# A change to a kernel

A Trainium2 kernel in raw Bass. Each change is traced through the code before it is run; then its result is given, and at the end why.

## The inputs

From the reference program:

~~~python
kernel_name = 'mk_prb_d1_jaxref_r8_fab4a4'
_drawn_inputs = setup_inputs
def setup_inputs(seed: int=0):
    np.random.seed(seed)
    _w = jnp.asarray
    def _L0_attn_setup():
        import jax, jax.numpy as jnp
        import numpy as np
        EPS = 1e-08
        GROUPS = 128
        def log_g(x):
            return jnp.where(x >= 0, jnp.log(jax.nn.relu(x) + 0.5 + EPS), -jax.nn.softplus(-x) + EPS)
        def grouped_linear(x, W):
            B, S, D = x.shape
            G = W.shape[0]
            xg = x.reshape(B, S, G, D // G)
            y = jnp.einsum('bsgi,goi->bsgo', xg, W)
            return y.reshape(B, S, -1)
        def parallel_scan_log(log_coeffs, log_values):
            a_star = jnp.cumsum(log_coeffs + EPS, axis=1)
            log_h0_plus_b_star = jax.lax.cumlogsumexp(log_values - a_star, axis=1)
            return jnp.exp(a_star + log_h0_plus_b_star)
        key = jax.random.key(seed)
        k_x, k_f, k_i, k_h = jax.random.split(key, 4)
        B, S, D, H = (4, 1024, 128, 128)
        din_g, dout_g = (D // GROUPS, H // GROUPS)
        fan_in = din_g
        bound = 1.0 / np.sqrt(fan_in)
        x_t = jax.random.normal(k_x, (B, S, D), dtype=jnp.float32)
        Wf = jax.random.uniform(k_f, (GROUPS, dout_g, din_g), jnp.float32, -bound, bound)
        Wi = jax.random.uniform(k_i, (GROUPS, dout_g, din_g), jnp.float32, -bound, bound)
        Wh = jax.random.uniform(k_h, (GROUPS, dout_g, din_g), jnp.float32, -bound, bound)
        return {'x_t': x_t, 'Wf': Wf, 'Wi': Wi, 'Wh': Wh}
    _L0_attn_in = _L0_attn_setup()
    def _L0_ffn_setup():
        import jax, jax.numpy as jnp
        import numpy as np
        TOP_K = 2
        key = jax.random.key(seed)
        ks = jax.random.split(key, 5)
        B, T, D, F, E = (4, 256, 128, 512, 8)
        s = 0.02
        return {'x': jax.random.normal(ks[0], (B, T, D), jnp.float32), 'gate_w': jax.random.normal(ks[1], (D, E), jnp.float32) * s, 'w1': jax.random.normal(ks[2], (E, D, F), jnp.float32) * s, 'w3': jax.random.normal(ks[3], (E, D, F), jnp.float32) * s, 'w2': jax.random.normal(ks[4], (E, F, D), jnp.float32) * s}
    _L0_ffn_in = _L0_ffn_setup()
    _d = {'L0_attn_x_t': _L0_attn_in['x_t'], 'L0_attn_Wf': _L0_attn_in['Wf'], 'L0_attn_Wi': _L0_attn_in['Wi'], 'L0_attn_Wh': _L0_attn_in['Wh'], 'L0_ffn_gate_w': _L0_ffn_in['gate_w'], 'L0_ffn_w1': _L0_ffn_in['w1'], 'L0_ffn_w3': _L0_ffn_in['w3'], 'L0_ffn_w2': _L0_ffn_in['w2']}
    _x0 = _d['L0_attn_x_t']
    _d['L0_attn_x_t'] = jax.random.normal(jax.random.fold_in(jax.random.key(seed), 1), (8, 256, 128), dtype=_x0.dtype)
    del _x0
    return _d
def setup_inputs(seed=0):
    import zlib
    import numpy as np
    out = dict(_drawn_inputs(seed))
    spreads = {}
    factors = {'L0_ffn_gate_w': 8.0,
     'L0_ffn_w1': 8.0,
     'L0_ffn_w3': 8.0,
     'L0_ffn_w2': 8.0,
     'L0_attn_Wf': 6.197,
     'L0_attn_Wi': 5.353}
    for name, (base, spread) in spreads.items():
        noise = np.random.default_rng([zlib.crc32(name.encode()), seed]).standard_normal(out[name].shape)
        drawn = base * np.exp(spread * noise) if base else spread * noise
        out[name] = jnp.asarray(drawn.astype(out[name].dtype))
    for name, factor in factors.items():
        out[name] = (out[name] * factor).astype(out[name].dtype)
    return out
~~~

## The kernel

This version passes the check below. Parts that the changes do not touch are left out, as marked.

~~~python
import math
from contextlib import ExitStack
import concourse.bass as bass
from concourse import mybir
ALU = mybir.AluOpType
ACT = mybir.ActivationFunctionType
AX = mybir.AxisListType
F32 = mybir.dt.float32
F16 = mybir.dt.float16
BF16 = mybir.dt.bfloat16
I32 = mybir.dt.int32
P = 128
TOP_K = 2
LN_EPS = 1e-5
EPS = 1e-8
LOOP = 4
MASKED = -3.0e38
ROUND = 1.5 * 2 ** 23
TINY = 2.0 ** -60
WARM_LOOP = 8
WARM_START = 12
WIDE = 16
WARM_CHOICE = (8, 2)
WARM_INVERSE = 28
WARM_BLOCKS = 24
def bcast(ap, pattern, offset=0):
    return bass.AP(ap.tensor, ap.offset + offset, [list(ap.ap[0])] + pattern)
def mixed_layer(nc, x, Wf, Wi, Wh, gate_w, w1, w3, w2, out):
    B, S, D = x.shape
    E, _, F = w1.shape
    T = B * S
    NT = T // P
    FC = F // P
    NSET = TOP_K * NT
    NB = T * TOP_K // P + E - 1
    assert D == P and T <= 2 ** 11 and 2 * LOOP < NB and S == 2 * P
    ROW = D + TOP_K
    GROUP = 8
    NG = NSET // GROUP
    AHEAD = 16
    EARLY = 10
    HOME = 4
    PARTS = [(q, q * NT // 4, NT // 4) for q in range(3)] + [(3, 3 * NT // 4, NT // 8), (3, 7 * NT // 8, NT // 8)]
    SETS = 4
    FIRST_SETS = 2
    POOL_TILES = 10
    x_rows = x.rearrange("b (p h) d -> p b h d", p=P)
    out_rows = out.rearrange("b (p h) d -> p b h d", p=P)
    xn_rows = nc.dram_tensor("xn_rows", [1 + T, ROW], F32).ap()
    y_rows = nc.dram_tensor("y_rows", [(TOP_K * NT + NB) * P, D], F32).ap()
    with ExitStack() as ctx:
        def sb(name, shape, dt=F32):
            return ctx.enter_context(nc.sbuf_tensor(name, shape, dt))
        def sem(name):
            return ctx.enter_context(nc.semaphore(name))
        w13_sb = sb("w13_sb", [P, SETS, 2, F])
        y_back_sb = sb("y_back_sb", [P, TOP_K * T])
        w2_sb = sb("w2_sb", [P, E * F])
        gate_sb = sb("gate_sb", [P, E])
        gate_mid = sb("gate_mid", [P, E])
        means = sb("means", [P, P])
        gru_cols = sb("gru_cols", [P, 3])
        half_wh = sb("half_wh", [P, 1])
        twice_wh = sb("twice_wh", [P, 1])
        tiny = sb("tiny", [P, 1])
        quarter = sb("quarter", [P, 1])
        half = sb("half", [P, 1])
        ident = sb("ident", [P, P])
        before = sb("before", [P, P], BF16)
        ones = sb("ones", [P, 2 * P], BF16)
        expert_worth = sb("expert_worth", [P, E])
        rounder = sb("rounder", [P, E])
        block_at = sb("block_at", [P, 1])
        row_up = sb("row_up", [P, P, GROUP], F16)
        row_no = sb("row_no", [P, P, GROUP], F16)
        block_no_of = sb("block_no_of", [P, NB, GROUP], F16)
        token_no1 = sb("token_no1", [P, NSET], F16)
        dump_row = sb("dump_row", [P, NB])
        keep_going = sb("keep_going", [P, E, NT])
        xs = sb("xs", [P, NT, D])
        xn = sb("xn", [P, NT, ROW])
        stats = sb("stats", [P, NT, 6])
        moments = sb("moments", [P, NT, 2])
        var = sb("var", [P, NT])
        root = sb("root", [P, NT])
        newton = sb("newton", [P, NT])
        rstd = sb("rstd", [P, NT])
        shift = sb("shift", [P, NT])
        masked = sb("masked", [P, NT, E])
        best_worth = sb("best_worth", [P, NT])
        is_choice = sb("is_choice", [P, TOP_K, NT, E], BF16)
        top_logit = sb("top_logit", [P, NT])
        gap = sb("gap", [P, NT])
        first_block = sb("first_block", [P, E + 1])
        tile_base = sb("tile_base", [P, E, NT])
        slot_block = sb("slot_block", [P, NSET], F16)
        slot_row = sb("slot_row", [P, NSET], F16)
        in_row = sb("in_row", [P, NG, P, GROUP], F16)
        in_block = sb("in_block", [P, NG, NB, GROUP], F16)
        second = sb("second", [P, NB])
        is_first = sb("is_first", [P, NB])
        empty = sb("empty", [P, NB])
        dest_a = sb("dest_a", [P, NB])
        second1 = sb("second1", [P, NB])
        any1 = sb("any1", [P, NB])
        zero_row = sb("zero_row", [1, ROW])
        index = sb("index", [P, NB, 2], I32)
        passed = sb("passed", [P, E])
        buffer_no = sb("buffer_no", [1, HOME])
        turns = sb("turns", [1, HOME])
        home_at = sb("home_at", [1, HOME], I32)
        expert_at = sb("expert_at", [1, NB], I32)
        expert_no = sb("expert_no", [1, NB], I32)
        xnT = sb("xnT", [P, T])
        f_part = sb("f_part", [P, T])
        i_part = sb("i_part", [P, T])
        xT = sb("xT", [P, T])
        turn1, turn2, relu2, lift, value_seq, keep_seq, time_seq = (
            sb(f"{what}_seq", [P, S]) for what in ("turn1", "turn2", "relu2", "lift", "value", "keep", "time"))
        h_seq = sb("h_seq", [P, B, S])
        def halves(seq):
            return seq[:, :].rearrange("d (h p) -> d h p", h=2)
        def by_tile(seq):
            return seq.rearrange("d (p h) -> d h p", h=2)
        xg = sb("xg", [P, AHEAD, ROW])
        first_share = sb("first_share", [P, LOOP])
        xgT = sb("xgT", [P, 2, P])
        silu = sb("silu", [P, 2, F])
        hT = sb("hT", [P, 2, F])
        slot_share = sb("slot_share", [P, AHEAD])
        yb = sb("yb", [P, HOME, D])
        y_back_at = [y_back_sb[:, k * T:(k + 1) * T].rearrange("p (t d) -> p t d", d=D) for k in range(TOP_K)]
        bank = [ctx.enter_context(nc.psum_tensor(f"bank{n}", [P, 512], F32)) for n in range(8)]
        gate_ps, up_ps = bank[0:2], bank[2:4]
        xgT_ps = bank[5][:, 0:P]
        h_ps = bank[0:4]
        y_ps = [bank[4][:, 0:P], bank[6][:, 0:P]]
        logits_ps, earlier_ps, total_ps = (bank[n][:, 0:NT * E] for n in (4, 5, 6))
        first_ps, second_ps = bank[7][:, 0:NB], bank[5][:, 0:NB]
        def spare(n, at, *shape):
            ap, dims = bank[n][:, at:at + math.prod(shape)], "abc"[:len(shape)]
            if len(shape) == 1:
                return ap
            return ap.rearrange(f"p ({' '.join(dims)}) -> p {' '.join(dims)}", **dict(zip(dims, shape)))
        expert_ps = bank[4][0:1, 0:NB]
        ONE = NT * E
        gate_mean = spare(5, ONE, E)
        hits, worth, next_logit = spare(4, ONE, NT, E), spare(4, 2 * ONE, NT, E), spare(4, 3 * ONE, NT)
        run_add, count, count_up = spare(6, ONE, E, NT), spare(6, 2 * ONE, E), spare(6, 2 * ONE + E, E)
        place_in, place_of = spare(5, 2 * ONE, NT, E), spare(5, 3 * ONE, NT, E)
        picked, place = spare(7, 2 * ONE, TOP_K, NT, E), spare(6, 3 * ONE, NSET)
        x_in = [sem(f"x_in{q}") for q in range(4)]
        cols_in = sem("cols_in")
        gate_in = sem("gate_in")
        w2_in = sem("w2_in")
        w13_in = [sem(f"w13_in{n}") for n in range(SETS)]
        row_up_ready = sem("row_up_ready")
        numbers_ready = sem("numbers_ready")
        ones_ready = sem("ones_ready")
        consts_zero = sem("consts_zero")
        consts_ready = sem("consts_ready")
        wh_ready = sem("wh_ready")
        stats_ready = sem("stats_ready")
        moments_ready = sem("moments_ready")
        var_ready = sem("var_ready")
        root_ready = sem("root_ready")
        rstd_step = sem("rstd_step")
        xT_ps_ready = sem("xT_ps_ready")
        xT_ready = sem("xT_ready")
        gate_mean_ready = sem("gate_mean_ready")
        gate_mid_ready = sem("gate_mid_ready")
        xn_by_pool = sem("xn_by_pool")
        xn_by_act = sem("xn_by_act")
        xn_stored = sem("xn_stored")
        zero_row_ready = sem("zero_row_ready")
        xnT_ps_ready = sem("xnT_ps_ready")
        xnT_by_dve = sem("xnT_by_dve")
        logits_ready = sem("logits_ready")
        routing_step = sem("routing_step")
        choice_ready = sem("choice_ready")
        totals_ready = sem("totals_ready")
        earlier_ready = sem("earlier_ready")
        place_step = sem("place_step")
        base_step = sem("base_step")
        slot_ready = sem("slot_ready")
        gap_step = sem("gap_step")
        gap_ready = sem("gap_ready")
        share_ready = sem("share_ready")
        slot_share_step = sem("slot_share_step")
        slot_share_ready = sem("slot_share_ready")
        in_row_ready = sem("in_row_ready")
        in_block_ready = sem("in_block_ready")
        inverse_ready = sem("inverse_ready")
        second_inverse_ready = sem("second_inverse_ready")
        second1_ready = sem("second1_ready")
        index_step = sem("index_step")
        index_ready = sem("index_ready")
        expert_step = sem("expert_step")
        buffer_no_ready = sem("buffer_no_ready")
        turns_step = sem("turns_step")
        home_ready = sem("home_ready")
        expert_ready = sem("expert_ready")
        open_ready = sem("open_ready")
        log_ready = sem("log_ready")
        cand_ready = sem("cand_ready")
        sure_step = sem("sure_step")
        diff_ready = sem("diff_ready")
        turn1_ready = sem("turn1_ready")
        update_ready = sem("update_ready")
        mix_ready = sem("mix_ready")
        value_ready = sem("value_ready")
        h_seq_ready = sem("h_seq_ready")
        with_x_ready = sem("with_x_ready")
        h_ps_ready = sem("h_ps_ready")
        gathered = [sem(f"gathered{j}") for j in range(AHEAD)]
        xgT_ps_ready = sem("xgT_ps_ready")
        xgT_ready = sem("xgT_ready")
        gate_done = sem("gate_done")
        up_done = sem("up_done")
        silu_ready = sem("silu_ready")
        hT_ready = sem("hT_ready")
        y_ps_ready = sem("y_ps_ready")
        yb_ready = sem("yb_ready")
        scattered = [sem(f"scattered{j}") for j in range(HOME)]
        y_back = [[sem(f"y_back{k}_{w}") for w in range(len(PARTS))] for k in range(TOP_K)]
        first_added = sem("first_added")
        out_ready = sem("out_ready")
        out_stored = sem("out_stored")
        block = ctx.enter_context(nc.Block())
        QT = NT // 4
        HT = NT // 2
        NCONST = 13
        def need(eng, what, c):
            if c >= 0:
                eng.wait_ge(what, c + 1)
        def landed(eng, what, c):
            if c >= 0:
                eng.wait_ge(what[c % len(what)], 16 * (c // len(what) + 1))
        FIRST = 2
        def beside(c, phase):
            at = c - FIRST - phase
            return at // LOOP if 0 <= at < B * LOOP and at % LOOP == 0 else None
        def in_pairs(tile, q):
            return tile[:, q * QT:(q + 1) * QT, :].rearrange("p (b h) d -> p b h d", h=2)
        def x_load(eng, q):
            eng.dma_start(in_pairs(xs, q), x_rows[:, 2 * q:2 * q + 2]).then_inc(x_in[q], 16)
        def y_load(eng, k, w):
            _, at, size = PARTS[w]
            rows = y_rows[k * T:(k + 1) * T, :].rearrange("(p t) d -> p t d", p=P)
            eng.dma_start(y_back_at[k][:, at:at + size, :], rows[:, at:at + size, :]).then_inc(y_back[k][w], 16)
        def flat(tile):
            return tile.rearrange("p t e -> p (t e)")
        @block.sync
        def _(sp):
            x_load(sp, 0)
            sp.dma_start(gate_sb[:, :], gate_w).then_inc(gate_in, 16)
            x_load(sp, 2)
            for n, src in enumerate((Wf, Wi, Wh)):
                sp.dma_start(gru_cols[:, n:n + 1], src.rearrange("g o i -> g (o i)")).then_inc(cols_in, 16)
            for g in range(4):
                experts = slice(2 * g, 2 * g + 2)
                sp.dma_start(w2_sb[:, 2 * g * F:(2 * g + 2) * F].rearrange("p (e c d) -> p e c d", e=2, c=FC),
                             w2[experts].rearrange("e (c p) d -> p e c d", p=P)).then_inc(w2_in, 16)
            def experts_of(first, count):
                regs = [sp.alloc_register(f"expert{first + n}") for n in range(count)]
                sp.reg_load(regs, expert_no[0:1, bass.ds(first, count)])
                return [sp.snap(reg, donate=True, min_val=0, max_val=E - 1) for reg in regs]
            def weights_in(c, expert):
                need(sp, up_done, c - SETS)
                for m, w in enumerate((w1, w3)):
                    sp.dma_start(w13_sb[:, c % SETS, m, :], w[bass.ds(expert, 1)].rearrange("e p f -> p (e f)")
                                 ).then_inc(w13_in[c % SETS], 16)
            sp.wait_ge(zero_row_ready, 1)
            sp.dma_start(xn_rows[0:1, :], zero_row[:, :]).then_inc(xn_stored, 16)
            sp.wait_ge(expert_ready, 1)
            for c in range(0, NB, LOOP):
                for n, expert in enumerate(experts_of(c, min(LOOP, NB - c))):
                    if c + n == FIRST_SETS:
                        landed(sp, gathered, 0)
                    weights_in(c + n, expert)
            sp.wait_ge(home_ready, 1)
            homes = [sp.value_load(home_at[0:1, j:j + 1], min_val=16, max_val=16 * (NB // HOME + 1))
                     for j in range(HOME)]
            for j in range(HOME):
                sp.wait_ge(scattered[j], homes[j])
            for w in range(len(PARTS)):
                for k in range(TOP_K):
                    y_load(sp, k, w)
            for n, (_, at, size) in enumerate(PARTS):
                sp.wait_ge(out_ready, n + 1)
                sp.dma_start(out_rows[:, at // 2:(at + size) // 2],
                             y_back_at[0][:, at:at + size, :].rearrange("p (b h) d -> p b h d", h=2)
                             ).then_inc(out_stored, 16)
            for b in range(NB - HOME, NB):
                landed(sp, scattered, b)
            sp.wait_ge(out_stored, 16 * len(PARTS))
        @block.gpsimd
        def _(pool):
            nc.gpsimd.memset(ones[:, :], 1.0 / P).then_inc(ones_ready, 1)
            nc.gpsimd.memset(ident[:, :], 0.0).then_inc(consts_zero, 1)
            nc.gpsimd.memset(before[:, :], 1.0 / P).then_inc(consts_zero, 1)
            nc.gpsimd.memset(keep_going[:, :, :], 1.0).then_inc(consts_zero, 1)
            nc.gpsimd.memset(means[:, :], 1.0 / P).then_inc(consts_ready, 1)
            pool.wait_ge(consts_zero, 3)
            nc.gpsimd.affine_select(out=ident[:, :], in_=ident[:, :], compare_op=ALU.not_equal, fill=1.0,
                                    base=0, pattern=[[-1, P]], channel_multiplier=1).then_inc(consts_ready, 1)
            nc.gpsimd.affine_select(out=before[:, :], in_=before[:, :], compare_op=ALU.is_gt, fill=0.0,
                                    base=0, pattern=[[1, P]], channel_multiplier=-1).then_inc(consts_ready, 1)
            nc.gpsimd.iota(block_at[:, :], [[0, 1]], base=0, channel_multiplier=1,
                           allow_small_or_imprecise_dtypes=True).then_inc(consts_ready, 1)
            nc.gpsimd.memset(keep_going[:, :, 0:1], 0.0).then_inc(consts_ready, 1)
            nc.gpsimd.memset(first_block[:, 0:1], 0.0).then_inc(consts_ready, 1)
# ... lines 313 to 315 left out
            nc.gpsimd.memset(half[:, :], 0.5 * (1.0 + EPS)).then_inc(consts_ready, 1)
            for tile, pattern, start, per_partition in (
                    (expert_worth[:, :], [[-1, E]], E, 0), (token_no1[:, :], [[0, TOP_K], [1, NT]], 1, NT),
                    (dump_row[:, :], [[P, NB]], TOP_K * T + 1, 1)):
                nc.gpsimd.iota(tile, pattern, base=start, channel_multiplier=per_partition,
                               allow_small_or_imprecise_dtypes=True).then_inc(consts_ready, 1)
            nc.gpsimd.memset(zero_row[:, :], 0.0).then_inc(zero_row_ready, 1)
            nc.gpsimd.iota(block_no_of[:, :, :], [[1, NB], [0, GROUP]], base=0, channel_multiplier=0,
                           allow_small_or_imprecise_dtypes=True).then_inc(numbers_ready, 1)
            nc.gpsimd.iota(row_up[:, :, :], [[2, P], [0, GROUP]], base=1 - P, channel_multiplier=0,
                           allow_small_or_imprecise_dtypes=True).then_inc(row_up_ready, 1)
            pool.wait_ge(row_up_ready, 1)
            nc.gpsimd.tensor_scalar(row_no[:, :, :], row_up[:, :, :], 1.0 / (2 * P), None, ALU.mult
# ... lines 329 to 333 left out
            nc.gpsimd.iota(buffer_no[:, :], [[-1, HOME]], base=HOME - 1, channel_multiplier=0,
                           allow_small_or_imprecise_dtypes=True).then_inc(buffer_no_ready, 1)
            pool.wait_ge(buffer_no_ready, 1)
            nc.gpsimd.tensor_scalar(buffer_no[:, :], buffer_no[:, :], 1.0 / HOME, -(HOME - 1) / (2 * HOME), ALU.mult,
                                    ALU.add).then_inc(buffer_no_ready, 1)
            pool.wait_ge(cols_in, 48)
            nc.gpsimd.tensor_scalar(half_wh[:, :], gru_cols[:, 2:3], 0.5, None, ALU.mult).then_inc(wh_ready, 1)
            nc.gpsimd.tensor_scalar(twice_wh[:, :], gru_cols[:, 2:3], 2.0, None, ALU.mult).then_inc(wh_ready, 1)
            def gather(b):
                j = b % AHEAD
                need(pool, xgT_ps_ready, b - AHEAD)
                need(pool, slot_share_ready, b - AHEAD)
                nc.gpsimd.indirect_dma_start(
                    xg[:, j, :], None, xn_rows, bass.IndirectOffsetOnAxis(ap=index[:, b, 0:1], axis=0)
                ).then_inc(gathered[j], 16)
            def scatter(b):
                need(pool, yb_ready, b)
                nc.gpsimd.indirect_dma_start(
                    y_rows, bass.IndirectOffsetOnAxis(ap=index[:, b, 1:2], axis=0), yb[:, b % HOME, :], None
                ).then_inc(scattered[b % HOME], 16)
# ... lines 354 to 366 left out
        def _(act):
# ... lines 368 to 370 left out
            def turned_raw(q):
                act.wait_ge(xT_ps_ready, q + 1)
                nc.scalar.activation(xT[:, q * QT * P:(q + 1) * QT * P], bank[q][:, :], ACT.Copy).then_inc(xT_ready, 1)
            def std_of(h):
                act.wait_ge(var_ready, h + 1)
                nc.scalar.activation(root[:, h * HT:(h + 1) * HT], var[:, h * HT:(h + 1) * HT], ACT.Sqrt
                                     ).then_inc(root_ready, 1)
# ... lines 378 to 396 left out
            for q in range(4):
                act.wait_ge(xnT_ps_ready, q + 1)
                for n, part in enumerate((f_part, i_part)):
                    nc.scalar.activation(part[:, q * QT * P:(q + 1) * QT * P], bank[q][:, :], ACT.Sigmoid,
                                         scale=gru_cols[:, n:n + 1]).then_inc(open_ready, 1)
                if q == 0:
# ... lines 403 to 412 left out
            def candidate(r):
                act.wait_ge(wh_ready, 2)
                act.wait_ge(xnT_by_dve, 4)
                need(act, mix_ready, r - 1)
                seq = bass.ds(r * S, S)
                nc.scalar.activation(turn2[:, :], xnT[:, seq], ACT.Tanh, scale=half_wh[:, :]).then_inc(cand_ready, 1)
                nc.scalar.activation(relu2[:, :], xnT[:, seq], ACT.Relu, scale=twice_wh[:, :]).then_inc(cand_ready, 1)
            def update_gate(r):
                need(act, diff_ready, r)
                need(act, h_seq_ready, r - 1)
                nc.scalar.activation(turn1[:, :], f_part[:, bass.ds(r * S, S)], ACT.Tanh, scale=0.5
                                     ).then_inc(turn1_ready, 1)
                act.wait_ge(turn1_ready, r + 1)
                nc.scalar.activation(lift[:, :], turn1[:, :], ACT.Identity, bias=quarter[:, :], scale=0.25
                                     ).then_inc(update_ready, 1)
                nc.scalar.activation(by_tile(keep_seq[:, :]), halves(turn1), ACT.Identity, bias=half[:, :],
                                     scale=-0.5 * (1.0 + EPS)).then_inc(update_ready, 1)
            def turned_x(c):
                need(act, xgT_ps_ready, c)
                need(act, up_done, c - 2)
                nc.scalar.activation(xgT[:, c % 2, :], xgT_ps, ACT.Copy).then_inc(xgT_ready, 1)
            def gate(c):
                need(act, gate_done, c)
                need(act, hT_ready, c - 2)
                nc.scalar.activation(silu[:, c % 2, :], gate_ps[c % 2][:, :], ACT.Silu).then_inc(silu_ready, 1)
            def act_block(c):
                if 0 < c < NB - 1:
                    turned_x(c + 1)
                gate(c)
                if beside(c, 0) is not None:
                    candidate(beside(c, 0))
                if beside(c, 2) is not None:
                    update_gate(beside(c, 2))
# ... lines 446 to 448 left out
        def _(dve):
            def stats_of(h):
                for t in range(h * HT, (h + 1) * HT):
                    if t % QT == 0:
                        dve.wait_ge(x_in[t // QT], 16)
                    if t == QT:
                        dve.wait_ge(gate_in, 16)
                        dve.wait_ge(gate_mean_ready, 1)
                        nc.vector.tensor_tensor(gate_mid[:, :], gate_sb[:, :], gate_mean, ALU.subtract
                                                ).then_inc(gate_mid_ready, 1)
                    nc.vector.bn_stats(stats[:, t, :], xs[:, t, :]).then_inc(stats_ready, 1)
            def moments_of(h):
                for t in range(h * HT, (h + 1) * HT):
                    dve.wait_ge(stats_ready, t + 1)
                    nc.vector.bn_aggr(moments[:, t, :], stats[:, t, :]).then_inc(moments_ready, 1)
                dve.wait_ge(moments_ready, (h + 1) * HT)
                nc.vector.tensor_scalar(var[:, h * HT:(h + 1) * HT], moments[:, h * HT:(h + 1) * HT, 1], LN_EPS,
                                        None, ALU.add).then_inc(var_ready, 1)
            def inverse_std():
                dve.wait_ge(root_ready, 2)
# ... lines 469 to 475 left out
                nc.vector.scalar_tensor_tensor(out=rstd[:, :], in0=newton[:, :], scalar=1.5, in1=rstd[:, :],
                                               op0=ALU.add, op1=ALU.mult).then_inc(rstd_step, 1)
                dve.wait_ge(rstd_step, 4)
                nc.vector.scalar_tensor_tensor(out=shift[:, :], in0=moments[:, :, 0], scalar=-1.0, in1=rstd[:, :],
                                               op0=ALU.mult, op1=ALU.mult).then_inc(rstd_step, 1)
            def turned(q):
                nc.vector.tensor_copy(xnT[:, q * QT * P:(q + 1) * QT * P], bank[q][:, :]).then_inc(xnT_by_dve, 1)
            stats_of(0)
            moments_of(0)
# ... lines 485 to 490 left out
            for k, logits, top in ((0, logits_ps.rearrange("p (t e) -> p t e", e=E), top_logit[:, :]),
# ... lines 492 to 504 left out
                if k == 0:
                    dve.wait_ge(choice_ready, 1)
                    nc.vector.scalar_tensor_tensor(out=flat(masked[:, :, :]), in0=flat(is_choice[:, 0, :, :]),
                                                   scalar=MASKED, in1=logits_ps, op0=ALU.mult,
                                                   op1=ALU.add).then_inc(routing_step, 1)
                    dve.wait_ge(routing_step, 5)
            nc.vector.tensor_tensor(gap[:, :], next_logit, top_logit[:, :], ALU.subtract).then_inc(gap_step, 1)
# ... lines 512 to 514 left out
            dve.wait_ge(totals_ready, 1)
            nc.vector.tensor_reduce(count, totals, AX.X, ALU.add).then_inc(place_step, 1)
            nc.vector.tensor_copy(run_add[:, :, 1:NT], totals[:, :, 0:NT - 1]).then_inc(base_step, 1)
            dve.wait_ge(place_step, 1)
            nc.vector.tensor_scalar(count_up, count, (P - 1) / (2 * P), ROUND, ALU.add, ALU.add
                                    ).then_inc(place_step, 1)
            dve.wait_ge(base_step, 2)
            nc.vector.tensor_tensor_scan(tile_base[:, :, :].rearrange("p e t -> p (e t)"),
                                         keep_going[:, :, :].rearrange("p e t -> p (e t)"),
                                         run_add.rearrange("p e t -> p (e t)"), 0.0, ALU.mult,
                                         ALU.add).then_inc(base_step, 1)
            dve.wait_ge(place_step, 2)
            nc.vector.tensor_tensor_scan(first_block[:, 1:E + 1], count_up, rounder[:, :], 0.0, ALU.add,
                                         ALU.subtract).then_inc(place_step, 1)
            dve.wait_ge(base_step, 3)
            dve.wait_ge(earlier_ready, 1)
            nc.vector.tensor_tensor(place_in, earlier_ps.rearrange("p (t e) -> p t e", e=E),
                                    tile_base[:, :, :].rearrange("p e t -> p t e"), ALU.add).then_inc(base_step, 1)
            dve.wait_ge(place_step, 3)
            dve.wait_ge(base_step, 4)
            nc.vector.tensor_tensor(place_of, place_in, bcast(first_block[:, 0:E], [[0, NT], [1, E]]),
                                    ALU.add).then_inc(place_step, 1)
            nc.vector.tensor_scalar(passed[:, :], first_block[:, 0:E], block_at[:, :], None, ALU.is_le
                                    ).then_inc(expert_step, 1)
            dve.wait_ge(place_step, 4)
            dve.wait_ge(choice_ready, 2)
            nc.vector.tensor_tensor(picked.rearrange("p k t e -> p k (t e)"),
                                    is_choice[:, :, :, :].rearrange("p k t e -> p k (t e)"),
                                    bcast(place_of, [[0, TOP_K], [1, NT * E]]), ALU.mult
                                    ).then_inc(place_step, 1)
            dve.wait_ge(place_step, 5)
            nc.vector.tensor_reduce(place.rearrange("p (k t) -> p k t", k=TOP_K), picked,
                                    AX.X, ALU.add).then_inc(place_step, 1)
            dve.wait_ge(place_step, 6)
            nc.vector.tensor_scalar(slot_block[:, :], place, ROUND, -ROUND, ALU.add, ALU.add
                                    ).then_inc(slot_ready, 1)
            dve.wait_ge(slot_ready, 1)
# ... lines 552 to 569 left out
            dve.wait_ge(inverse_ready, 1)
            nc.vector.tensor_tensor(index[:, :, 0], first_ps, second1[:, :], ALU.add).then_inc(index_ready, 1)
            nc.vector.tensor_tensor(any1[:, :], first_ps, second1[:, :], ALU.add).then_inc(index_step, 1)
            dve.wait_ge(open_ready, 8)
            turned(0)
# ... lines 575 to 582 left out
            nc.vector.scalar_tensor_tensor(out=dest_a[:, :], in0=any1[:, :], scalar=-1.0, in1=second[:, :],
                                           op0=ALU.add, op1=ALU.add).then_inc(index_step, 1)
            dve.wait_ge(index_step, 5)
            nc.vector.tensor_tensor(index[:, :, 1], dest_a[:, :], empty[:, :], ALU.add).then_inc(index_ready, 1)
            def shares_from(c):
                j, count = c % AHEAD, min(LOOP, NB - c)
                for n in range(count):
                    landed(dve, gathered, c + n)
                need(dve, yb_ready, c + count - 1 - AHEAD)
                nc.vector.tensor_tensor(first_share[:, 0:count], xg[:, j:j + count, D], is_first[:, c:c + count],
                                        ALU.mult).then_inc(slot_share_step, 1)
                dve.wait_ge(slot_share_step, c // LOOP + 1)
                nc.vector.tensor_tensor(slot_share[:, j:j + count], first_share[:, 0:count],
                                        xg[:, j:j + count, D + 1], ALU.max).then_inc(slot_share_ready, count)
            def turned_x(c):
                need(dve, xgT_ps_ready, c)
                nc.vector.tensor_copy(xgT[:, c % 2, :], xgT_ps).then_inc(xgT_ready, 1)
            def gated(c):
                need(dve, up_done, c)
                need(dve, silu_ready, c)
                need(dve, y_ps_ready, c - 2)
                nc.vector.tensor_tensor(hT[:, c % 2, :], silu[:, c % 2, :], up_ps[c % 2][:, :], ALU.mult
                                        ).then_inc(hT_ready, 1)
            def result(c):
                need(dve, y_ps_ready, c)
                landed(dve, scattered, c - HOME)
                need(dve, slot_share_ready, c)
                nc.vector.tensor_scalar(yb[:, c % HOME, :], y_ps[c % 2], slot_share[:, c % AHEAD:c % AHEAD + 1], None,
                                        ALU.mult).then_inc(yb_ready, 1)
            def sure(r, n):
                dve.wait_ge(log_ready, 2)
                seq, part = bass.ds(r * S, S), (f_part, i_part)[n]
                nc.vector.scalar_tensor_tensor(out=part[:, seq], in0=xnT[:, seq], scalar=gru_cols[:, n:n + 1],
                                               in1=part[:, seq], op0=ALU.mult, op1=ALU.min).then_inc(sure_step, 1)
            def difference(r):
                seq = bass.ds(r * S, S)
                dve.wait_ge(sure_step, 2 * r + 2)
                nc.vector.tensor_tensor(f_part[:, seq], i_part[:, seq], f_part[:, seq], ALU.subtract
                                        ).then_inc(diff_ready, 1)
            def mixed(r):
                dve.wait_ge(cand_ready, 2 * r + 2)
                nc.vector.scalar_tensor_tensor(out=value_seq[:, :], in0=turn2[:, :], scalar=2.0 * EPS,
                                               in1=relu2[:, :], op0=ALU.min, op1=ALU.add).then_inc(mix_ready, 1)
            def scanned(r):
                dve.wait_ge(mix_ready, r + 1)
                dve.wait_ge(update_ready, 2 * r + 2)
                nc.vector.scalar_tensor_tensor(out=by_tile(time_seq[:, :]), in0=halves(value_seq), scalar=1.0,
                                               in1=halves(lift), op0=ALU.add, op1=ALU.mult).then_inc(value_ready, 1)
                dve.wait_ge(value_ready, r + 1)
                nc.vector.tensor_tensor_scan(h_seq[:, r, :], keep_seq[:, :], time_seq[:, :], 0.0, ALU.mult, ALU.add
                                             ).then_inc(h_seq_ready, 1)
            def with_x(r):
                dve.wait_ge(h_seq_ready, r + 1)
                x_seq = xT[:, r * S:(r + 1) * S].rearrange("d (h p) -> d h p", h=2)
                nc.vector.tensor_tensor(x_seq, by_tile(h_seq[:, r, :]), x_seq, ALU.add).then_inc(with_x_ready, 1)
            def turns_needed():
                dve.wait_ge(buffer_no_ready, 2)
                nc.vector.scalar_tensor_tensor(out=turns[:, :], in0=bcast(first_block[0:1, E:E + 1], [[0, HOME]]),
                                               scalar=1.0 / HOME, in1=buffer_no[:, :], op0=ALU.mult, op1=ALU.add
                                               ).then_inc(turns_step, 1)
                dve.wait_ge(turns_step, 1)
                nc.vector.tensor_scalar(turns[:, :], turns[:, :], ROUND, -ROUND, ALU.add, ALU.add
                                        ).then_inc(turns_step, 1)
                dve.wait_ge(turns_step, 2)
                nc.vector.tensor_scalar(home_at[:, :], turns[:, :], 16.0, None, ALU.mult).then_inc(home_ready, 1)
            def dve_block(c):
                gated(c)
                if c % LOOP == 0:
                    shares_from(c)
                if c > 0:
                    result(c - 1)
                if beside(c, 0) is not None:
                    sure(beside(c, 0), 0)
                    sure(beside(c, 0), 1)
                if beside(c, 1) is not None:
                    difference(beside(c, 1))
                if beside(c, 2) is not None:
                    mixed(beside(c, 2))
                if beside(c, 3) is not None:
                    scanned(beside(c, 3))
                if beside(c, 5) is not None:
                    with_x(beside(c, 5))
                if c == FIRST + 1:
                    turns_needed()
            turned_x(0)
            turned(1)
            turned(3)
            turned_x(1)
            for c in range(NB):
                dve_block(c)
            result(NB - 1)
            for n, (q, at, size) in enumerate(PARTS):
                tiles = slice(at, at + size)
                with_h = h_ps[q].rearrange("p (t d) -> p t d", d=D)[:, at - q * QT:at - q * QT + size, :]
                dve.wait_ge(h_ps_ready, q + 1)
                for k in range(TOP_K):
                    dve.wait_ge(y_back[k][n], 16)
                    if k == 1:
                        dve.wait_ge(first_added, n + 1)
                    nc.vector.tensor_tensor(y_back_at[0][:, tiles, :], (with_h, y_back_at[0][:, tiles, :])[k],
                                            y_back_at[k][:, tiles, :], ALU.add
                                            ).then_inc(out_ready if k == 1 else first_added, 1)
        @block.tensor
        def _(pe):
            def stay_warm(count, idle_bank=7):
                def idle_product():
                    nc.tensor.matmul(bank[idle_bank][:, 0:2 * P], ones[:, 0:P], ones[:, :], start=True, stop=True)
                if count >= WARM_LOOP:
                    with pe.Fori(0, count // WARM_LOOP):
                        for _ in range(WARM_LOOP):
                            idle_product()
                for _ in range(count % WARM_LOOP):
                    idle_product()
            def turn_raw(q):
                pe.wait_ge(x_in[q], 16)
                for t in range(q * QT, (q + 1) * QT):
                    last = nc.tensor.transpose(bank[q][:, (t % QT) * P:(t % QT + 1) * P], xs[:, t, :], ident[:, :])
                last.then_inc(xT_ps_ready, 1)
            def logits_of(q):
                pe.wait_ge(xT_ready, q + 1)
                for t in range(q * QT, (q + 1) * QT):
                    last = nc.tensor.matmul(bank[4][:, t * E:(t + WIDE) * E], xT[:, t * P:(t + 1) * P],
                                            bcast(gate_mid[:, :], [[0, WIDE], [1, E]]), start=True, stop=True)
                return last
            def turn_xn(q):
                by_act, by_pool = min((q + 1) * QT, POOL_TILES), (q + 1) * QT - POOL_TILES
                pe.wait_ge(xn_by_act, by_act)
                if by_pool > 0:
                    pe.wait_ge(xn_by_pool, by_pool)
                for t in range(q * QT, (q + 1) * QT):
                    last = nc.tensor.transpose(bank[q][:, (t % QT) * P:(t % QT + 1) * P], xn[:, t, 0:D], ident[:, :])
                last.then_inc(xnT_ps_ready, 1)
            pe.wait_ge(ones_ready, 1)
            stay_warm(WARM_START)
            pe.wait_ge(consts_ready, NCONST)
            turn_raw(0)
            pe.wait_ge(gate_in, 16)
            nc.tensor.matmul(gate_mean, means[:, :], gate_sb[:, :], start=True, stop=True).then_inc(gate_mean_ready, 1)
            turn_raw(1)
            pe.wait_ge(gate_mid_ready, 1)
            logits_of(0)
            turn_raw(2)
            logits_of(1)
            turn_raw(3)
            logits_of(2)
            logits_of(3).then_inc(logits_ready, 1)
            for k in range(TOP_K):
                stay_warm(WARM_CHOICE[k])
                pe.wait_ge(choice_ready, k + 1)
                picks = flat(is_choice[:, k, :, :])
                total = nc.tensor.matmul(total_ps, ones[:, 0:P], picks, start=(k == 0), stop=(k == TOP_K - 1))
                earlier = nc.tensor.matmul(earlier_ps, before[:, :], picks, start=(k == 0), stop=(k == TOP_K - 1))
                if k == 0:
                    turn_xn(0)
# ... lines 737 to 742 left out
            for e in range(E):
                last = nc.tensor.matmul(expert_ps, passed[:, e:e + 1], ident[:, 0:NB], start=(e == 0), stop=(e == E - 1))
            last.then_inc(expert_step, 1)
            pe.wait_ge(place_step, 5)
            stay_warm(WARM_INVERSE, 5)
            pe.wait_ge(in_block_ready, 2)
            for n in range(NG):
                g = (n + NG // 2) % NG
                pe.wait_ge(in_row_ready, n + 1)
                for j in range(GROUP):
                    last = nc.tensor.matmul((first_ps, second_ps)[g >= NG // 2], in_row[:, g, :, j],
                                            bcast(in_block[:, g, :, :], [[GROUP, NB]], j),
                                            start=(n % 2 == 0 and j == 0), stop=(n % 2 == 1 and j == GROUP - 1))
                if n == NG // 2 - 1:
                    last.then_inc(second_inverse_ready, 1)
            last.then_inc(inverse_ready, 1)
            def weights_of(name, first, count):
                regs = [pe.alloc_register(f"{name}_at{n}") for n in range(count)]
                pe.reg_load(regs, expert_at[0:1, bass.ds(first, count)])
                return [pe.snap(reg, donate=True, min_val=0, max_val=(E - 1) * F) for reg in regs]
            def product(out_ps, c, m):
                for f in range(FC):
                    chunk = slice(f * P, (f + 1) * P)
                    last = nc.tensor.matmul(out_ps[:, chunk], w13_sb[:, c % SETS, m, chunk], xgT[:, c % 2, :],
                                            start=True, stop=True)
                return last
            def turn_x(c):
                landed(pe, gathered, c)
                need(pe, xgT_ready, c - 1)
                nc.tensor.transpose(xgT_ps, xg[:, c % AHEAD, 0:D], ident[:, :]).then_inc(xgT_ps_ready, 1)
            def up(c):
                pe.wait_ge(w13_in[c % SETS], 32 * (c // SETS + 1))
                need(pe, xgT_ready, c)
                need(pe, silu_ready, c - 2)
                need(pe, hT_ready, c - 2)
                if c < 2:
                    pe.wait_ge(xnT_by_dve, 2 * c + 1)
                product(gate_ps[c % 2], c, 0).then_inc(gate_done, 1)
                if c == 0:
                    turn_x(1)
                if c < 2:
                    pe.wait_ge(xnT_by_dve, 2 * c + 2)
                product(up_ps[c % 2], c, 1).then_inc(up_done, 1)
            def down(c, at):
                if c == 0:
                    pe.wait_ge(w2_in, 64)
                need(pe, hT_ready, c)
                need(pe, yb_ready, c - 2)
                for f in range(FC):
                    last = nc.tensor.matmul(y_ps[c % 2], hT[:, c % 2, f * P:(f + 1) * P],
                                            w2_sb[:, bass.ds(at + f * D, D)], start=(f == 0), stop=(f == FC - 1))
                last.then_inc(y_ps_ready, 1)
            def turn_seq(q):
                for t in range(q * QT, (q + 1) * QT):
                    last = nc.tensor.transpose(h_ps[q][:, (t % QT) * P:(t % QT + 1) * P], xT[:, t * P:(t + 1) * P],
                                               ident[:, :])
                last.then_inc(h_ps_ready, 1)
            def pe_block(c, weights_at):
                if 0 < c < NB - 1:
                    turn_x(c + 1)
                up(c)
                if c > 0:
                    down(c - 1, weights_at[c - 1])
            weights_at = []
            pe.wait_ge(expert_ready, 2)
            weights_at += weights_of("first", 0, LOOP + 2)
            stay_warm(WARM_BLOCKS, 6)
            pe.wait_ge(index_ready, 1)
            turn_x(0)
            for c in range(NB):
                if c >= LOOP and c % LOOP == 0 and len(weights_at) < NB:
                    at = len(weights_at)
                    weights_at += weights_of(f"from{at}", at, min(LOOP, NB - at))
                pe_block(c, weights_at)
            down(NB - 1, weights_at[NB - 1])
            pe.wait_ge(with_x_ready, B)
            for q in range(4):
                turn_seq(q)
_INS = ['L0_attn_x_t', 'L0_attn_Wf', 'L0_attn_Wi', 'L0_attn_Wh', 'L0_ffn_gate_w', 'L0_ffn_w1', 'L0_ffn_w3', 'L0_ffn_w2']
_OUTS = [((8, 256, 128), 'float32')]
def kernel(**inputs):
    import numpy as _np
    import concourse.bacc as _bacc
    from concourse import mybir as _mybir
    from concourse.bass_utils import run_bass_kernel_spmd as _run
    nc = _bacc.Bacc("TRN2", target_bir_lowering=False, num_devices=1)
    arrays, args = {}, []
    for name in _INS:
        a = _np.ascontiguousarray(inputs[name])
        arrays[f"in_{name}_dram"] = a
        args.append(nc.dram_tensor(f"in_{name}_dram", a.shape, _mybir.dt.from_np(a.dtype), kind="ExternalInput").ap())
    for i, (shape, dtype) in enumerate(_OUTS):
        dt = _mybir.dt.from_np(_np.dtype(dtype))
        args.append(nc.dram_tensor(f"out_{i}_dram", shape, dt, kind="ExternalOutput").ap())
    mixed_layer(nc, *args)
    r = _run(nc, [arrays], core_ids=[0])
    got = tuple(r.results[0][f"out_{i}_dram"] for i in range(len(_OUTS)))
    return got[0]
~~~

## The check

Each version is built for the chip and then run in the instruction-level simulator with its race detector on. The run must end, and the outputs must be finite and agree with the reference within bounds. A version can fail by a data race, a semaphore race, a deadlock, NaN or inf, wrong values, a read of memory that it has not written, or a refusal by the build. The simulator fills memory that was never written with NaN and refuses most reads of bytes that still belong to an earlier tile.

## Change 1, to the kernel above

~~~diff
--- before.py
+++ after.py
@@ -39,6 +39,7 @@
     NG = NSET // GROUP
     AHEAD = 16
     EARLY = 10
+    BY_PE = 2
     HOME = 4
     PARTS = [(q, q * NT // 4, NT // 4) for q in range(3)] + [(3, 3 * NT // 4, NT // 8), (3, 7 * NT // 8, NT // 8)]
     SETS = 4
@@ -224,6 +225,7 @@
         scattered = [sem(f"scattered{j}") for j in range(HOME)]
         y_back = [[sem(f"y_back{k}_{w}") for w in range(len(PARTS))] for k in range(TOP_K)]
         first_added = sem("first_added")
+        second_added = sem("second_added")
         out_ready = sem("out_ready")
         out_stored = sem("out_stored")
         block = ctx.enter_context(nc.Block())
@@ -675,13 +677,16 @@
                 tiles = slice(at, at + size)
                 with_h = h_ps[q].rearrange("p (t d) -> p t d", d=D)[:, at - q * QT:at - q * QT + size, :]
                 dve.wait_ge(h_ps_ready, q + 1)
-                for k in range(TOP_K):
-                    dve.wait_ge(y_back[k][n], 16)
-                    if k == 1:
-                        dve.wait_ge(first_added, n + 1)
-                    nc.vector.tensor_tensor(y_back_at[0][:, tiles, :], (with_h, y_back_at[0][:, tiles, :])[k],
-                                            y_back_at[k][:, tiles, :], ALU.add
-                                            ).then_inc(out_ready if k == 1 else first_added, 1)
+                first, both = y_back_at[0][:, tiles, :], y_back_at[1][:, tiles, :]
+                dve.wait_ge(y_back[0][n], 16)
+                if q >= BY_PE:
+                    dve.wait_ge(second_added, n - BY_PE + 1)
+                    nc.vector.tensor_tensor(first, with_h, first, ALU.add).then_inc(out_ready, 1)
+                else:
+                    nc.vector.tensor_tensor(first, with_h, first, ALU.add).then_inc(first_added, 1)
+                    dve.wait_ge(first_added, n + 1)
+                    dve.wait_ge(y_back[1][n], 16)
+                    nc.vector.tensor_tensor(first, first, both, ALU.add).then_inc(out_ready, 1)
         @block.tensor
         def _(pe):
             def stay_warm(count, idle_bank=7):
@@ -818,6 +823,13 @@
             pe.wait_ge(with_x_ready, B)
             for q in range(4):
                 turn_seq(q)
+            for w, (q, at, size) in enumerate(PARTS):
+                if q >= BY_PE:
+                    pe.wait_ge(y_back[1][w], 16)
+                    for t in range(at, at + size):
+                        last = nc.tensor.matmul(h_ps[q][:, (t % QT) * P:(t % QT + 1) * P], ident[:, :],
+                                                y_back_at[1][:, t, :], start=False, stop=True, skip_group_check=True)
+                    last.then_inc(second_added, 1)
 _INS = ['L0_attn_x_t', 'L0_attn_Wf', 'L0_attn_Wi', 'L0_attn_Wh', 'L0_ffn_gate_w', 'L0_ffn_w1', 'L0_ffn_w3', 'L0_ffn_w2']
 _OUTS = [((8, 256, 128), 'float32')]
 def kernel(**inputs):
~~~

### Trace

1. The diff, hunk by hunk.
   - Hunk 1 adds the constant `BY_PE = 2`.
   - Hunk 2 adds the semaphore `second_added`.
   - Hunk 3 rewrites the DVE tail. For q 0 and 1 it keeps two adds through `first_added`, then `out_ready`. For q 2 and 3 it does one add of `with_h` (banks 2 and 3) and `y_back_at[0]`, after a wait on `second_added`.
   - Hunk 4 adds PE matmuls after the `turn_seq` loop: `ident` as stationary operand, `y_back_at[1][:, t, :]` as moving operand, output in `h_ps[q]` with `start=False`.

2. Constants. x is [8, 256, 128], so T = 2048, NT = 16, QT = 4 and B = 8. PARTS becomes (0,0,4), (1,4,4), (2,8,4), (3,12,2), (3,14,2). The PE loop handles w = 2, 3, 4. `NB` = 2048*2/128 + 7 = 39.

3. Semaphore counts. `last.then_inc(second_added, 1)` runs for w = 2, 3, 4 and gives 1, 2, 3. The DVE waits for `n - BY_PE + 1`, which is 1, 2, 3 for n = 2, 3, 4. The mix of q in the condition and n in the count is harmless, since q >= 2 exactly when n >= 2. `first_added` is raised at n = 0 and 1 and awaited at 1 and 2. `out_ready` is raised once per part, five times, as SP expects with `sp.wait_ge(out_ready, n + 1)`. These counts agree.

4. Can the new waits form a cycle? PE waits for `y_back[1][w]`. Those loads are issued by SP once the `scattered` counts are met, and the scatters need `yb_ready` from `result(c)`, which the DVE issues before its tail. The DVE's wait on `h_ps_ready` is met by `turn_seq`, which precedes the new PE loop. SP issues all ten loads before it first waits on `out_ready`. No cycle is seen.

5. SBUF ordering. For q >= 2 the DVE no longer waits on `y_back[1][n]`, but it no longer reads `y_back_at[1]` there. PE reads it after `pe.wait_ge(y_back[1][w], 16)`, the full DMA count. No instruction writes `y_back_at[1]` later. `first` for q >= 2 is read after `dve.wait_ge(y_back[0][n], 16)`. For q < 2, `both` is read after `dve.wait_ge(y_back[1][n], 16)` and `first` after `first_added`. Every read has its producer awaited.

6. Operands. `ident` is F32 [128,128] and the moving tile is F32 [128,128] in SBUF. The output is 128 fp32 columns inside one bank. lhsT.T @ rhs with the identity gives the tile itself, in token-by-feature layout, the layout that `turn_seq` leaves in `h_ps`. The DVE add takes one PSUM input. Shapes and memories are fine.

7. Does `start=False` really add to what `turn_seq` put there? The Trainium skill's page "PSUM — Partial Sum Buffer" states that a matmul without the first flag adds only where the written bit is set and overwrites where it is clear. It also states that a write with the first flag clears the bits of the whole 2 KiB bank on the quadrants it touches, then sets only its own columns. The state of the bits after `turn_seq(2)` therefore decides.

8. Do the fp32 transposes carry the first flag? `nc.tensor.transpose(...)` names no flag. In the passing code `turn_raw(q)` fills bank q, and `turn_xn(q)` later transposes different data into the same columns. A flagless fp32 transpose would find those bits set and add xn to raw x, and the sigmoids would read the sum. Only transposes of 1- or 2-byte elements never accumulate, and these are fp32. So each transpose starts its own group and clears the bank's bits.

9. Bank 2 by hand. `turn_seq(2)` writes t = 8 to columns 0..127, bits set there. t = 9 clears the bank and sets 128..255. t = 10 clears and sets 256..383. t = 11 clears and sets 384..511. The data of all four tiles remain, but only columns 384..511 have bits. `turn_seq(3)` touches bank 3 only.

10. The new matmuls at w = 2. t = 8 finds bits clear, so it overwrites h + x with the second expert's row. t = 9 and t = 10 do the same. t = 11 finds bits set and adds correctly. Because `start=False` clears nothing, the matmuls do not disturb each other.

11. Bank 3. After `turn_seq(3)` only the columns of t = 15 have bits. At w = 3, t = 12 and 13 overwrite. At w = 4, t = 14 overwrites and t = 15 adds. Six of sixteen tiles, 8, 9, 10, 12, 13 and 14, lose h + x.

12. Could another line restore the sum? `nc.vector.tensor_tensor(first, with_h, first, ALU.add)` then adds only the first expert's rows, and the result is stored. For those tiles the output is y0 + y1 without the recurrence and the residual. x is drawn from a unit normal, so the error is of order 1. The values are finite, since every operand was written. `skip_group_check=True` asks to bypass the group check, so that check gives no reason for a refusal.

13. Is PE writing a bank that the DVE is reading? Parts 3 and 4 share bank 3. The DVE reads columns 0..255 after `second_added` reaches 2, while PE may write columns 256..511 as soon as `y_back[1][4]` lands. No wait orders PE behind that read. The bytes are disjoint, but the same PSUM page says two engines on one bank and quadrant collide even at disjoint columns. The two 128 KiB loads of part 4 arrive at about the time of that read, so overlap is possible but depends on timing. At bank 2 the DVE reads after all four matmuls and nobody writes afterwards. For q = 0 and 1 the new PE matmuls are at banks 2 and 3.

14. Weighing. Lost written bits in banks 2 and 3 happen on every schedule and damage six tiles by large finite amounts. The shared use of bank 3 is a real second hazard, yet it needs coinciding accesses, and it has no overlapping bytes. The forecast is wrong values, with the bank conflict as the alternative.

Verdict before the run: it gives wrong values (chance of passing: 3 in 100).

### Result

The version failed with a data race.

~~~text
PsumBankConflict: PSUM bank conflict (core 0): DVE READ(bank3) and the earlier PE WRITE(bank3) both use PSUM bank 3, partitions 0-31, and nothing orders them: the earlier instruction is PE instruction #698 and engine DVE is only synchronized with PE instructions through #696.
Prior Instruction I-3736 :  PE Matmult out=[dt.float32@bank3_set+384:[[512, 128], [1, 128]]] in=[dt.float32@y_back_sb_set+3968:[[4096, 128], [1, 128]], dt.float32@ident_set:[[128, 128], [1, 128]]] start_tensor_calc=False stop_tensor_calc=True tile_size=(128, 128) tile_position=(0, 0)  update:S[second_added]++1
Current Instruction I-1824 : DVE TensorTensor wait:S[second_added]>=2 out=[dt.float32@y_back_sb_set+1536:[[4096, 128], [1, 256]]] in=[dt.float32@bank3_set:[[512, 128], [1, 256]], dt.float32@y_back_sb_set+1536:[[4096, 128], [1, 256]]] op=AluOpType.add  update:S[out_ready]++1
~~~

## Trying a fix

Step 13 found it: PE #698, t = 15 at bank3+384, is unordered with the DVE read of bank3 columns 0..255 behind `second_added`>=2. PE needs `out_ready` >= 4 before part 4. Steps 9 to 11 also hold, so each tile needs its own turn-and-add group.

~~~diff
--- before.py
+++ after.py
@@ -677,5 +677,5 @@
                 tiles = slice(at, at + size)
                 with_h = h_ps[q].rearrange("p (t d) -> p t d", d=D)[:, at - q * QT:at - q * QT + size, :]
-                dve.wait_ge(h_ps_ready, q + 1)
+                dve.wait_ge(h_ps_ready, min(q + 1, BY_PE))
                 first, both = y_back_at[0][:, tiles, :], y_back_at[1][:, tiles, :]
                 dve.wait_ge(y_back[0][n], 16)
@@ -822,12 +822,15 @@
             down(NB - 1, weights_at[NB - 1])
             pe.wait_ge(with_x_ready, B)
-            for q in range(4):
+            for q in range(BY_PE):
                 turn_seq(q)
             for w, (q, at, size) in enumerate(PARTS):
                 if q >= BY_PE:
                     pe.wait_ge(y_back[1][w], 16)
+                    if PARTS[w - 1][0] == q:
+                        pe.wait_ge(out_ready, w)
                     for t in range(at, at + size):
-                        last = nc.tensor.matmul(h_ps[q][:, (t % QT) * P:(t % QT + 1) * P], ident[:, :],
-                                                y_back_at[1][:, t, :], start=False, stop=True, skip_group_check=True)
+                        both_ps = h_ps[q][:, (t % QT) * P:(t % QT + 1) * P]
+                        nc.tensor.matmul(both_ps, xT[:, t * P:(t + 1) * P], ident[:, :], start=True, stop=False)
+                        last = nc.tensor.matmul(both_ps, ident[:, :], y_back_at[1][:, t, :], start=False, stop=True)
                     last.then_inc(second_added, 1)
 _INS = ['L0_attn_x_t', 'L0_attn_Wf', 'L0_attn_Wi', 'L0_attn_Wh', 'L0_ffn_gate_w', 'L0_ffn_w1', 'L0_ffn_w3', 'L0_ffn_w2']
~~~

Each tile of banks 2 and 3 is turned by an identity product and the second row is added before any other start clears the bits. PE enters part 4 only after the DVE's fourth `out_ready`, which needs `second_added` at 2 and nothing later from PE, so no cycle forms. `h_ps_ready` now ends at 2, matched by the capped wait. The remaining risk is a bound or order check on the new group; the pairing resembles `down`. Chance of passing: 91 in 100.

The patched version passed the check.

The run confirms that the race is gone and that values agree; it was not made on a chip. The patch cures the fault, and PE still adds the second rows. It gives up turning banks 2 and 3 before `y_back[1]` lands, and PE's part 4 work during DVE's part 3 add. "each tile needs its own" group is too strong: setting the first flag once per bank would also keep the sums. No run tested the pairing alone.

## Why change 1 failed

The deciding rule, from the message, is that accesses by two engines to one bank and partition group must be ordered, even at disjoint columns.

Before the change, `turn_seq` raised `h_ps_ready` after all four transposes of a bank, and PE wrote nothing there afterwards.

The Trainium skill's PSUM page says a PE write meeting a DVE read in one bank and quadrant raises an error and can corrupt the read. A chip would be harmed whenever the two overlap in time, which nothing prevents.

The trace in hindsight. Step 13 found the exact pair: "No wait orders PE behind that read". Step 14 then ranked it below the values because it "needs coinciding accesses, and it has no overlapping bytes". The check forbids accesses that nothing orders, so the missing edge decided the result, and the run stopped there before outputs were compared.

The lost sums of steps 9 to 12 were not tested: the failing run did not reach the comparison. They rest on step 8's inference that each transpose clears its bank's bits. The patched version avoids the question: in banks 2 and 3 each tile's `start=True` matmul is followed directly by its `start=False` partner, before the next tile can clear the bits. Its pass therefore neither confirms nor refutes those steps.

To carry over. When PE work is added to a tail that DVE reads part by part, map each part to its bank and partition group and check that the semaphore value DVE awaits covers every PE write to that bank and group, disjoint columns included, or that PE waits for DVE's read before it writes there again. An unordered pair of accesses by two engines in one bank and partition group fails the race check even where the bytes are disjoint, so rank it above wrong values.
